# A change to a kernel

A Trainium2 kernel in Tile for eight cores. Each change is traced through the code before it is run; then its result is given, and at the end why.

## The inputs

From the reference program:

~~~python
kernel_name = 'mk_prb_d2_jaxref_r8_20e143'
~~~

The reference program's inputs, by name, type and shape, before any split over the cores:

~~~text
L0_attn_x: bfloat16 [16, 512, 128]
L0_attn_W_kv_down: bfloat16 [128, 128]
L0_attn_W_k_up: bfloat16 [128, 128]
L0_attn_W_v_up: bfloat16 [128, 128]
L0_attn_W_q: bfloat16 [128, 128]
L0_attn_W_q_rope: bfloat16 [128, 32]
L0_attn_W_k_rope: bfloat16 [128, 32]
L0_attn_W_o: bfloat16 [128, 128]
L0_ffn_norm_gamma: bfloat16 [128]
L0_ffn_slot_norm_gamma: bfloat16 [128]
L0_ffn_slot_embeds: bfloat16 [8, 64, 128]
L0_ffn_w1: bfloat16 [8, 128, 512]
L0_ffn_b1: bfloat16 [8, 512]
L0_ffn_w2: bfloat16 [8, 512, 128]
L0_ffn_b2: bfloat16 [8, 128]
L1_attn_w_kv_down: bfloat16 [128, 128]
L1_attn_w_kv_up: bfloat16 [128, 2048]
L1_attn_w_q: bfloat16 [128, 1024]
L1_attn_w_out: bfloat16 [1024, 128]
L1_ffn_gate_w: bfloat16 [16, 128]
L1_ffn_expert_bias: bfloat16 [16]
L1_ffn_w_gate: bfloat16 [16, 128, 128]
L1_ffn_w_up: bfloat16 [16, 128, 128]
L1_ffn_w_down: bfloat16 [16, 128, 128]
L1_ffn_shared_gate_w: bfloat16 [128, 128]
L1_ffn_shared_up_w: bfloat16 [128, 128]
L1_ffn_shared_down_w: bfloat16 [128, 128]
~~~

## The kernel

This version passes the check below. Parts that the changes do not touch are left out, as marked.

~~~python
import numpy as np
import concourse.bass as bass
import concourse.tile as tile
from concourse import mybir
F32 = mybir.dt.float32
F16 = mybir.dt.float16
BF16 = mybir.dt.bfloat16
ALU = mybir.AluOpType
ACT = mybir.ActivationFunctionType
AX = mybir.AxisListType
def input_shard_spec():
    return {"L0_attn_x": (("core_a", "core_b", "hbm"), None, None)}
def _consts():
    import ml_dtypes
    p = np.arange(128)
    c = {}
    c["ident"] = np.eye(128)
    elo = np.zeros((128, 128)); ehi = np.zeros((128, 128))
    elo[p, p % 64] = 1; ehi[p, 64 + p % 64] = 1
    c["elo"] = elo; c["ehi"] = ehi
    r = (p % 64)[:, None]
    col = np.arange(64)[None, :]
# ... lines 23 to 50 left out
    km = np.zeros((128, 4), np.float32)
# ... lines 52 to 59 left out
    cs16 = np.concatenate([np.tile(cos32, (4, 1)), np.tile(sin32, (4, 1))], 1).astype(np.float16)
    return bf, offs, cs16, km
def kernel(tc, ins, outs):
    from contextlib import ExitStack
    nc = tc.nc
    with ExitStack() as es:
# ... lines 66 to 68 left out
        k.I = {n: v[:] for n, v in ins.items()}
        k.out = outs[0][:]
        k.wp = es.enter_context(tc.sbuf_pool(name="w", bufs=1))
        k.sp = es.enter_context(tc.sbuf_pool(name="s", bufs=2))
        k.pp = es.enter_context(tc.sbuf_pool(name="pt", bufs=3))
        k.st_pool = es.enter_context(tc.psum_pool(name="st", bufs=2))
        k.g_pool = es.enter_context(tc.psum_pool(name="g", bufs=1))
        k.run()
SHARED = {"q10": "km0", "q11": "km1", "k10": "ee0", "k11": "ee1", "v10": "rawgu", "y10": "hT", "vy11": "w12",
          "x1": "wkvu", "ln20xl": "ln10xl", "ln21xl": "ln11xl", "rawd": "yT1", "mine": "zz0", "every0": "km0", "every1": "km1", "wTd": "zz1"}
class Kernel:
    def W(self, shape, dt, name):
        return self.wp.tile(shape, dt, name=name, tag=SHARED.get(name, name))
    def G(self, shape=None, dt=F32, tag="s", name=None):
        return self.g_pool.tile(shape or [128, 512], dt, name=name or "g", tag=tag, bufs=3 if tag == "s" else 1)
    def S(self, shape, dt, name, bufs=None):
        return self.sp.tile(shape, dt, name=name, tag=name, bufs=bufs)
    def mm(self, o, l, r, start=True, stop=True):
        return self.nc.tensor.matmul(o, lhsT=l, rhs=r, start=start, stop=stop, skip_group_check=True)
    def copy(self, eng, o, i, mul=None):
        nc = self.nc
        if eng is nc.scalar:
            nc.scalar.copy(o, i) if mul is None else nc.scalar.mul(o, i, mul)
        else:
            eng.tensor_copy(o, i) if mul is None else eng.tensor_scalar(o, i, mul, None, ALU.mult)
    def C(self, k):
        o, n = self.offs[k]
        return self.cb[:, o:o + n]
    def pow_(self, o, i, n, half):
        self.nc.gpsimd.tensor_tensor(o, i, self.powc[:, 8:8 + n] if half else self.powc[:, 0:n], ALU.pow)
    def transposes(self, srcs, o_psum, dt):
        for j, s in enumerate(srcs):
            self.nc.tensor.transpose(o_psum[:, j, :], s, self.id16[:] if dt == F16 else self.C("ident"))
    def load(self, name, shape, src, eng=None, dt=BF16):
        t = self.W(shape, dt, name)
        (eng or self.nc.sync).dma_start(out=t[:], in_=src)
        return t
    def const_loads(self):
        nc, W = self.nc, self.W
        bfc, self.offs, cs16, km = _consts()
        self.bf_d = nc.inline_tensor(bfc, name="cbf")
        self.cs_d = nc.inline_tensor(cs16, name="ccs")
        self.km_d = nc.inline_tensor(km, name="ckm")
        self.id16 = W([128, 128], F16, "id16")
        self.ones16 = W([128, 128], F16, "ones16")
        self.powc = W([128, 16], F32, "powc")
        nc.vector.memset(self.powc[:, 0:8], -0.5)
        nc.vector.memset(self.powc[:, 8:16], 0.5)
        nc.vector.memset(self.ones16[:], 1.0)
        self.hls = [W([128, 4, 128], BF16, f"hl{j}") for j in range(2)]
        for h in self.hls:
            nc.gpsimd.memset(h[:], 0.0)
    def loads(self):
        nc, I, W, load = self.nc, self.I, self.W, self.load
        P = nc.gpsimd
        self.xt = load("xt", [128, 2, 4, 128], I["L0_attn_x"].rearrange("b (p t) d -> p b t d", t=4))
        self.cb = W([128, self.bf_d.shape[1]], BF16, "cb")
        nc.scalar.dma_start(out=self.cb[:], in_=self.bf_d[:])
        self.wkd = load("wkd", [128, 128], I["L0_attn_W_kv_down"])
# ... lines 128 to 133 left out
        self.kmc = load("kmc", [128, 4], self.km_d[:], None, F32)
        self.slot = load("slot", [128, 4, 128], I["L0_ffn_slot_embeds"].rearrange("e s d -> (e s) d").rearrange("(t p) d -> p t d", p=128))
# ... lines 136 to 143 left out
        self.w12 = W([128, 8192], BF16, "w12")
# ... lines 145 to 152 left out
        self.wo0 = load("wo0", [128, 128], I["L0_attn_W_o"])
        self.wkd1 = load("wkd1", [128, 128], I["L1_attn_w_kv_down"])
        self.wkvu = load("wkvu", [128, 2048], I["L1_attn_w_kv_up"])
# ... lines 156 to 160 left out
        for nm, k, sk in (("g", "w_gate", "shared_gate_w"), ("u", "w_up", "shared_up_w"), ("d", "w_down", "shared_down_w")):
# ... lines 162 to 168 left out
    def prep_l0(self):
        nc, W, G, mm = self.nc, self.W, self.G, self.mm
        V, P = nc.vector, nc.gpsimd
        V.tensor_copy(self.id16[:], self.C("ident"))
        gp = G([128, 1, 128], BF16)
        self.transposes([self.wkd[:]], gp, BF16)
        wkT = W([128, 128], BF16, "wkT")
        V.tensor_copy(wkT[:], gp[:, 0, :])
        rsw = W([128, 4, 32], BF16, "rsw")
        for src, o in ((self.wqr, 0), (self.wkr, 2)):
            P.tensor_copy(rsw[:, o, :], src[:])
            P.tensor_copy(rsw[:, o + 1, 0:16], src[:, 16:32])
            P.tensor_copy(rsw[:, o + 1, 16:32], src[:, 0:16])
        g0 = G()
        mm(g0[:, 0:128], wkT[:], self.wku[:])
        mm(g0[:, 256:320], wkT[:], rsw[:, 2:4, :].rearrange("p a b -> p (a b)"))
        mm(g0[:, 128:256], wkT[:], self.wvu[:])
        self.wzq = W([128, 2, 128], F16, "wzq")
        self.wzk = W([128, 2, 128], F16, "wzk")
        V.memset(self.wzq[:], 0.0)
        V.memset(self.wzk[:], 0.0)
        wr = self.wr = W([128, 2, 2, 32], F16, "wr")
        for ab in range(2):
            P.tensor_copy(wr[:, ab, 0, :], rsw[:, ab, :])
        V.tensor_copy(wr[:, :, 1, :], g0[:, 256:320].rearrange("p (a r) -> p a r", a=2))
        P.tensor_copy(self.wzq.rearrange("p z (a r) -> p z a r", a=2)[:, :, :, 32:64], self.wq0.rearrange("p (z a r) -> p z a r", z=2, a=2))
        V.tensor_copy(self.wzk.rearrange("p z (a r) -> p z a r", a=2)[:, :, :, 32:64], g0[:, 0:128].rearrange("p (z a r) -> p z a r", z=2, a=2))
        self.wv0 = W([128, 128], F16, "wv0")
        V.tensor_copy(self.wv0[:], g0[:, 128:256])
    def prep_l1(self):
        nc, W, G, mm = self.nc, self.W, self.G, self.mm
        gp = G([128, 2, 128], BF16)
        self.transposes([self.wkd1[:], self.gwr[:]], gp, BF16)
        wkT1 = W([128, 2, 128], BF16, "wkT1")
        nc.vector.tensor_copy(wkT1[:], gp[:])
        self.gwT = wkT1[:, 1, 0:16]
        self.wkv = W([128, 2048], F16, "wkv")
        for j in range(4):
            g = G()
            mm(g[:], wkT1[:, 0, :], self.wkvu[:, 512 * j:512 * j + 512])
            nc.vector.tensor_copy(self.wkv[:, 512 * j:512 * j + 512], g[:])
    def prep_ffn(self, nm):
        G = self.G
        t = self.W([128, 17, 128], BF16, "wT" + nm)
        for c0 in range(0, 17, 8):
            n = min(8, 17 - c0)
            g = G([128, 8, 128], BF16)
            self.transposes([self.raw[nm][:, c0 + j, :] for j in range(n)], g, BF16)
            self.nc.vector.tensor_copy(t[:, c0:c0 + n, :], g[:, 0:n, :])
        self.wT[nm] = t
    def layernorm(self, src, want_rms, pfx):
        nc, W = self.nc, self.W
        V, P = nc.vector, nc.gpsimd
        mv = W([128, 4, 2], F32, pfx + "mv")
        for t in range(4):
            stt = self.S([128, 6], F32, "bst", 4)
            V.bn_stats(stt[:], src[:, t, :])
            V.bn_aggr(mv[:, t, :], stt[:])
        ve = W([128, 4], F32, pfx + "ve")
        V.tensor_scalar(ve[:], mv[:, :, 1], 1e-5, None, ALU.add)
        rstd = W([128, 4], F32, pfx + "rstd")
        self.pow_(rstd[:], ve[:], 4, False)
        xl = W([128, 4, 128], F16, pfx + "xl")
        for t in range(4):
            V.tensor_scalar(xl[:, t, :], src[:, t, :], mv[:, t, 0:1], rstd[:, t:t + 1], ALU.subtract, ALU.mult)
        if not want_rms:
            return xl, None
        n2 = W([128, 4], F32, pfx + "n2")
        P.tensor_tensor(n2[:], mv[:, :, 1], rstd[:], ALU.mult)
        P.tensor_tensor(n2[:], n2[:], rstd[:], ALU.mult)
        P.tensor_scalar(n2[:], n2[:], 128.0, None, ALU.mult)
        n1 = W([128, 4], F32, pfx + "n1")
        self.pow_(n1[:], n2[:], 4, True)
        V.tensor_scalar(n1[:], n1[:], 1e-12, None, ALU.max)
        sc = W([128, 4], F32, pfx + "sc")
        V.reciprocal(sc[:], n1[:])
        xr = W([128, 4, 128], F16, pfx + "xr")
        for t in range(4):
            P.tensor_scalar(xr[:, t, :], xl[:, t, :], sc[:, t:t + 1], float(128 ** 0.5), ALU.mult, ALU.mult)
        return xl, xr
    def transposed(self, src, name, eng, natural):
        g = self.G([128, 4, 128], F16)
        self.transposes([src[:, t, :] for t in range(4)], g, F16)
        o = self.W([128, 512], F16, name)
        if natural:
            self.copy(eng, o.rearrange("d (p t) -> d t p", t=4), g[:])
        else:
            self.copy(eng, o[:], g.rearrange("d t p -> d (t p)"))
        return o
    def slots_norm(self):
        nc, W = self.nc, self.W
        V, P = nc.vector, nc.gpsimd
        smv = W([128, 4, 2], F32, "smv")
        for t in range(4):
            stt = self.S([128, 6], F32, "bst", 4)
            V.bn_stats(stt[:], self.slot[:, t, :])
            V.bn_aggr(smv[:, t, :], stt[:])
        sn2 = W([128, 4], F32, "sn2")
        P.tensor_tensor(sn2[:], smv[:, :, 0], smv[:, :, 0], ALU.mult)
        P.tensor_tensor(sn2[:], sn2[:], smv[:, :, 1], ALU.add)
        P.tensor_scalar(sn2[:], sn2[:], 128.0, None, ALU.mult)
        sn1 = W([128, 4], F32, "sn1")
        self.pow_(sn1[:], sn2[:], 4, True)
        V.tensor_scalar(sn1[:], sn1[:], 1e-12, None, ALU.max)
        sni = W([128, 4], F32, "sni")
        V.reciprocal(sni[:], sn1[:])
        snh = W([128, 4, 128], F16, "snh")
        for t in range(4):
            V.tensor_scalar(snh[:, t, :], self.slot[:, t, :], sni[:, t:t + 1], None, ALU.mult)
        gamf = self.gamf = W([128, 2], F32, "gamf")
        V.tensor_copy(gamf[:], self.gam[:])
        gg = W([128, 1], F32, "gg")
        V.scalar_tensor_tensor(gg[:], gamf[:, 0:1], float(128 ** 0.5), gamf[:, 1:2], ALU.mult, ALU.mult)
        gsn = self.G([128, 4, 128], F16)
        self.transposes([snh[:, t, :] for t in range(4)], gsn, F16)
        self.snT = W([128, 512], F16, "snT")
        V.tensor_scalar(self.snT[:], gsn.rearrange("p t q -> p (t q)"), gg[:], None, ALU.mult)
    def rope(self):
        W, V = self.W, self.nc.vector
        gA, gB = self.G(), self.G()
        for b in range(2):
            for ab, g in ((0, gA), (1, gB)):
                self.mm(g[64 * b:64 * b + 64, :], self.wr[:, ab].rearrange("p a r -> p (a r)"), self.xlT[b][:])
        ra = W([128, 512], F16, "ra")
        rb = W([128, 512], F16, "rb")
        self.rp = W([128, 512], F16, "rope")
        V.tensor_tensor(ra[:], gA[:], self.cs[:, 0:512], ALU.mult)
        V.tensor_tensor(rb[:], gB[:], self.cs[:, 512:1024], ALU.mult)
        V.tensor_tensor(self.rp[:], ra[:], rb[:], ALU.add)
    def l0_proj(self, b):
        W, V, mm = self.W, self.nc.vector, self.mm
        zz = W([128, 2, 2, 512], F16, f"zz{b}")
        km = W([128, 2, 4, 512], F16, f"km{b}")
        v = W([128, 4, 16, 9], F16, f"v0{b}")
        self.nc.gpsimd.memset(v[:, :, :, 8:9], 1.0)
        for z in range(2):
            for s, w in enumerate((self.wzq, self.wzk)):
                g = self.G()
                mm(g[:], w[:, z, :], self.xlT[b][:], True, False)
                mm(g[:], self.C("place")[:, 128 * (2 * b + s):128 * (2 * b + s) + 128], self.rp[:], False, True)
                V.tensor_copy(zz[:, z, s, :], g[:])
            for i in range(4):
                V.tensor_scalar(km[:, z, i, :], zz[:, z, 1, :], self.kmc[:, i:i + 1], None, ALU.mult)
            if z == 0:
                g = self.G()
                for t in range(4):
                    mm(g[:, 128 * t:128 * t + 128], self.xlT[b][:, 128 * t:128 * t + 128], self.wv0[:])
                V.tensor_copy(v[:, :, :, 0:8], g.rearrange("p (t h d) -> p t h d", t=4, h=16))
        return zz, km, v
    def att_max(self, M, q, k, i):
        mm, V, C = self.mm, self.nc.vector, self.C
        for qb in (3, 2, 1, 0):
            n = 128 * (qb + 1)
            for a in range(2):
                r = slice(64 * a, 64 * a + 64)
                g = self.G(tag="s", name="S")
                mm(g[:, 0:n], q[r, 128 * qb:128 * qb + 128], k[r, 0:n], True, False)
                mm(g[:, n - 128:n - 64], C("elo")[r, :], C("m0")[r, :], False, False)
                mm(g[:, n - 64:n], C("ehi")[r, :], C("mt")[r, :], False, True)
                V.tensor_reduce(M[:, qb, 2 * i + a:2 * i + a + 1], g[:, 0:n], AX.X, ALU.max, negate=True)
            yield
    def att_mT(self, M):
        P = self.nc.gpsimd
        self.hi = getattr(self, "hi", 0) + 1
        hl = self.hls[self.hi % 2]
        V = self.nc.vector
# ... lines 335 to 342 left out
    def att_exp(self, q, k, i, mT, scale):
        mm, C = self.mm, self.C
        dt = F16 if mT is not None else BF16
        pt = self.pp.tile([128, 2, 10, 128], dt, name="pt", tag="pt")
        for base, parts in ((0, ((0, 0),)), (4, ((1, 0), (3, 384))), (8, ((2, 0),))):
            st = self.st_pool.tile([128, 2, 512], F32, name="st", tag="st")
# ... lines 349 to 374 left out
    PB = (0, 4, 8, 7)
    def pv(self, o, pt, a, vt, h, first):
        for qb in range(4):
            for kb in range(qb + 1):
                self.mm(o[:, qb, :], pt[:, a, self.PB[kb] + qb - kb, :], vt[:, kb, h, :], first, qb == 3 and kb == 3)
                first = False
    def l0_attn(self, b, zz, km, v, safe, z):
        if z == 0:
            self.ys[b] = self.W([128, 4, 16, 8], F16, f"y0{b}")
        y = self.ys[b]
        prev = None
        mT = None
        if safe:
            M = self.S([128, 4, 8], F32, "M")
            for i in range(4):
                for _ in self.att_max(M, zz[:, z, 0, :], km[:, z, i, :], i):
                    yield
            mT = self.att_mT(M)
        for i in range(4):
            for c, pt in enumerate(self.att_exp(zz[:, z, 0, :], km[:, z, i, :], i, mT, float(40 ** -0.5))):
                if prev and c < 2:
                    self.l0_pv(b, y, v, prev, c)
                yield
            prev = (pt, z, i)
        for a in range(2):
            self.l0_pv(b, y, v, prev, a)
            yield
    def l0_pv(self, b, y, v, prev, a):
        V = self.nc.vector
        pt, z, i = prev
        if i == 0 and a == 0:
            self.acc0 = self.G([128, 4, 8, 9], tag="acc", name="acc0")
        acc = self.acc0
        self.pv(acc[:, :, 4 * a + i, :], pt, a, v, 8 * z + 4 * a + i, i == 0 and a == 0)
        if i == 3 and a == 1:
            rc = self.RC[:, 2 * b + z]
            V.reciprocal(rc, acc[:, :, :, 8:9])
            V.tensor_tensor(y[:, :, 8 * z:8 * z + 8, :], acc[:, :, :, 0:8], rc.to_broadcast([128, 4, 8, 8]), ALU.mult)
    def moe_dispatch(self, b):
        W, G, mm = self.W, self.G, self.mm
        V, A = self.nc.vector, self.nc.scalar
        xrT, xr, snT = self.xrT[b], self.xr[b], self.snT
        nm = W([128, 4], F16, f"nm{b}")
        ncx = W([128, 4], F16, f"nc{b}")
        for t in range(4):
            g = G()
            mm(g[:], xrT[:, 128 * t:128 * t + 128], snT[:])
            V.tensor_reduce(nm[:, t:t + 1], g[:], AX.X, ALU.max, negate=True)
            g = G()
            mm(g[:], snT[:, 128 * t:128 * t + 128], xrT[:])
            V.tensor_reduce(ncx[:, t:t + 1], g[:], AX.X, ALU.max, negate=True)
            yield
        ee = W([128, 2, 4, 512], F16, f"ee{b}")
        self.ee[b] = ee
        for t in range(4):
            for l, r, neg, o in ((xrT, snT, ncx, 0), (snT, xrT, nm, 1)):
                g = G()
                mm(g[:], l[:, 128 * t:128 * t + 128], r[:], True, False)
                for j in range(4):
                    mm(g[:, 128 * j:128 * j + 128], neg[:, j:j + 1].to_broadcast([128, 128]), self.id16[:], False, j == 3)
                self.exps.append(A.activation(ee[:, o, t, :], g[:], ACT.Exp))
            yield
        gc = G([128, 4])
        for j in range(4):
            for t in range(4):
                mm(gc[:, j:j + 1], ee[:, 0, t, 128 * j:128 * j + 128], self.ones16[:, 0:1], j == 0 and t == 0, t == 3)
        rc = self.S([128, 4], F16, "rcd")
        V.reciprocal(rc[:], gc[:])
        gs, gb = G(), G()
        for t in range(4):
            mm(gs[:], xr[:, t, :], ee[:, 0, t, :], t == 0, t == 3)
        for j in range(4):
            mm(gb[:, 128 * j:128 * j + 128], rc[:, j:j + 1].to_broadcast([128, 128]), self.id16[:], j == 0, j == 3)
        gsb = self.S([128, 512], F32, "gsb", 1)
        V.tensor_scalar(gsb[:], gs[:], self.gamf[:, 0:1], None, ALU.mult)
        V.tensor_tensor(self.slT[:, b, :], gsb[:], gb[:], ALU.mult)
        yield
    def moe_h(self, b):
        for c in range(4):
            g = self.G()
            self.mm(g[:], self.b1p[:, 128 * c:128 * c + 128], self.C("esel"), True, False)
            for e in range(8):
                self.mm(g[:, 64 * e:64 * e + 64], self.w1[:, e, 128 * c:128 * c + 128], self.slT[:, b, 64 * e:64 * e + 64], False, e == 7)
            ge = self.nc.scalar.activation(self.hT[:, c, b, :], g[:], ACT.Gelu)
            if not self.gelus:
                self.after(ge, *self.exps)
            self.gelus.append(ge)
            yield
    def moe_eo(self, b):
        g = self.G([128, 4, 128])
        for a in range(2):
            for j in range(4):
                e = 2 * j + a
                yield
                for c in range(4):
                    self.mm(g[64 * a:64 * a + 64, j, :], self.hT[:, c, b, 64 * e:64 * e + 64], self.w2[:, 4 * e + c, :], c == 0, c == 3)
        self.nc.vector.tensor_tensor(self.eo[:, b, :, 0:128], g[:], self.b2bc[:], ALU.add)
    def l0_out(self, b):
        V, mm = self.nc.vector, self.mm
        y, e2, x1 = self.ys[b], self.ee[b][:, 1], self.x1
        g = self.G([128, 4, 128], F16)
        self.transposes([y[:, t].rearrange("p h d -> p (h d)") for t in range(4)], g, F16)
        yT = self.W([128, 512], F16, f"yT0{b}")
        V.tensor_copy(yT[:], g.rearrange("d t p -> d (t p)"))
        yTs = yT.rearrange("d (p t) -> d t p", t=4)
        yield
        for tp in range(2):
            g = self.G([128, 2, 256])
            ga = self.G([128, 2, 128])
            for k in range(2):
                t = 2 * tp + k
                for j in range(4):
                    mm(g[:, k, 0:129], e2[:, j, 128 * t:128 * t + 128], self.eo[:, b, j, :], j == 0, j == 3)
                mm(ga[:, k, :], yTs[:, t, :], self.wo0[:])
            rc = self.S([128, 2], F32, "rco")
            V.reciprocal(rc[:], g[:, :, 128])
            for k in range(2):
                t = 2 * tp + k
                V.scalar_tensor_tensor(x1[:, b, t, :], g[:, k, 0:128], rc[:, k:k + 1], self.xt[:, b, t, :], ALU.mult, ALU.add)
            V.tensor_tensor(x1[:, b, 2 * tp:2 * tp + 2, :], x1[:, b, 2 * tp:2 * tp + 2, :], ga[:], ALU.add)
            yield
    def ln2(self, b):
        l, _ = self.layernorm(self.x1[:, b], False, f"ln2{b}")
        yield
        g = self.G([128, 4, 128], F16)
        self.transposes([l[:, t, :] for t in range(4)], g, F16)
        self.nc.vector.tensor_copy(self.xn1T[:, b].rearrange("d (p t) -> d t p", t=4), g[:])
        yield
    def routing(self, b):
        nc, S = self.nc, self.S
        V, A, P = nc.vector, nc.scalar, nc.gpsimd
        xs = self.xn1T[:, b].rearrange("d (p t) -> d t p", t=4)
        g = self.G([128, 4, 16])
        for t in range(4):
            self.mm(g[:, t, :], xs[:, t, :], self.gwT)
        s = S([128, 4, 16], F32, "rs")
        self.after(A.activation(s[:], g[:], ACT.Exp, scale=-1.0), *self.gelus[-1:])
        yield
        V.tensor_scalar(s[:], s[:], 1.0, None, ALU.add)
        V.reciprocal(s[:], s[:])
        se = S([128, 4, 16], F32, "rse")
        V.tensor_tensor(se[:], s[:], self.ebias[:].unsqueeze(1).to_broadcast([128, 4, 16]), ALU.add)
        mr = S([128, 4, 16], F32, "rmr")
        for t in range(4):
            m8 = S([128, 8], F32, "m8")
            V.max(m8[:], se[:, t, :])
            V.match_replace(mr[:, t, :], m8[:], se[:, t, :], -1e30)
            if t % 2:
                yield
        V.tensor_tensor(mr[:], mr[:], se[:], ALU.not_equal)
        V.tensor_tensor(s[:], s[:], mr[:], ALU.mult)
        sm = S([128, 4], F32, "rsm")
        V.tensor_reduce(sm[:], s[:], AX.X, ALU.add)
        V.reciprocal(sm[:], sm[:])
        cw = S([128, 4, 16], F16, "rcw")
        V.scalar_tensor_tensor(cw[:], s[:], 2.826, sm[:].unsqueeze(2).to_broadcast([128, 4, 16]), ALU.mult, ALU.mult)
        yield
        gt = self.G([128, 4, 128], F16)
        for t in range(4):
            nc.tensor.transpose(gt[0:16, t, :], cw[:, t, :], self.id16[:])
        cT = S([16, 512], F16, "rcT")
        V.tensor_copy(cT.rearrange("e (p t) -> e t p", t=4), gt[0:16])
        nc.sync.dma_start(out=self.cd[b], in_=cT[:])
    def scale_inputs(self, b, hh):
        nc = self.nc
        t = self.xc[b][hh] = self.pp.tile([128, 8, 512], F16, name="cbc", tag="cbc", bufs=4)
        nc.sync.dma_start(out=t[:], in_=self.cd[b][8 * hh:8 * hh + 8, :].partition_broadcast(128))
        for e in range(8):
            nc.gpsimd.tensor_tensor(t[:, e, :], t[:, e, :], self.xn1T[:, b], ALU.mult)
            yield
    def l1_proj(self, b):
        W, mm, A = self.W, self.mm, self.nc.scalar
        x = self.xn1T[:, b]
        q = W([128, 8, 512], F16, f"q1{b}")
        k = W([128, 8, 512], F16, f"k1{b}")
        if b == 0:
            v = W([128, 4, 16, 65], F16, "v10")
            y = W([128, 4, 16, 64], F16, "y10")
        else:
            vy = W([128, 8256], F16, "vy11")
            v = vy[:, 0:4160].rearrange("p (t h d) -> p t h d", t=4, h=16)
            y = vy[:, 4160:8256].rearrange("p (t h d) -> p t h d", t=4, h=16)
        self.nc.gpsimd.memset(v[:, :, :, 64:65], 1.0)
        V = self.nc.vector
        self.qkvy[b] = (q, k, v, y)
        for p in range(8):
            g = self.G()
            mm(g[:], self.wq1[:, 128 * p:128 * p + 128], x)
            self.copy(A, q[:, p, :], g[:], 0.125)
            g = self.G()
            mm(g[:], self.wkv[:, 128 * p:128 * p + 128], x)
            self.copy(V if p % 2 else A, k[:, p, :], g[:])
            yield
        for t in range(4):
            for hh in range(2):
                g = self.G()
                mm(g[:], x[:, 128 * t:128 * t + 128], self.wkv[:, 1024 + 512 * hh:1536 + 512 * hh])
                self.copy(V if hh else A, v[:, t, 8 * hh:8 * hh + 8, 0:64], g.rearrange("p (h d) -> p h d", d=64))
            yield
    def l1_max(self, b, gr):
        q, k, v, y = self.qkvy[b]
        M = self.S([128, 4, 8], F32, "M")
        for i in range(4):
            p = 4 * gr + i
            yield from self.att_max(M, q[:, p, :], k[:, p, :], i)
        self.mTs[b, gr] = self.att_mT(M)
        yield
    def l1_exp(self, b, gr):
        q, k, v, y = self.qkvy[b]
        mT = self.mTs[b, gr]
        for i in range(4):
            p = 4 * gr + i
            for c, pt in enumerate(self.att_exp(q[:, p, :], k[:, p, :], i, mT, 1.0)):
                if self.prev and c < 2:
                    self.l1_pv(c)
                yield
            self.prev = (pt, b, p)
    def l1_pv(self, a):
        V, A = self.nc.vector, self.nc.scalar
        pt, b, p = self.prev
        q, k, v, y = self.qkvy[b]
        h = 2 * p + a
        acc = self.G([128, 4, 65], tag="acc", name="acc")
        self.pv(acc, pt, a, v, h, True)
        rc = self.S([128, 4, 1], F32, "rc1", 4)
        V.reciprocal(rc[:], acc[:, :, 64:65])
        if a:
            for t in range(4):
                A.activation(y[:, t, h, :], acc[:, t, 0:64], ACT.Copy, scale=rc[:, t, :])
        else:
            V.tensor_tensor(y[:, :, h, :], acc[:, :, 0:64], rc[:].to_broadcast([128, 4, 64]), ALU.mult)
    def l1_out(self, b):
        nc, mm = self.nc, self.mm
        y = self.qkvy[b][3].rearrange("p t h d -> p t (h d)")
        yT = self.W([128, 8, 512], F16, "yT1")
        for t in range(4):
            g = self.G([128, 8, 128], F16)
            self.transposes([y[:, t, 128 * c:128 * c + 128] for c in range(8)], g, F16)
            self.copy(nc.scalar if t % 2 else nc.vector, yT[:, :, 128 * t:128 * t + 128], g[:])
            yield
        go = self.G([128, 4, 128])
        yield
        yTs = yT.rearrange("d c (p t) -> d c t p", t=4)
        for t in range(4):
            for c in range(8):
                mm(go[:, t, :], yTs[:, c, t, :], self.wo1[:, c, :], c == 0, c == 7)
            yield
        nc.vector.tensor_tensor(self.x1[:, b], self.x1[:, b], go[:], ALU.add)
    def ffn(self, b):
        mm, V, A = self.mm, self.nc.vector, self.nc.scalar
        x = self.xn1T[:, b]
        acc = self.G([128, 4, 128], tag="acc", name="accf")
# ... lines 627 to 631 left out
        for e in range(17):
            if e % 3 < 2:
                st = self.st_pool.tile([128, 2, 512], F32, name="stf", tag="st")
# ... lines 635 to 653 left out
    def stage_a(self, safe):
        nc, W = self.nc, self.W
        self.loads()
        self.xl, self.xr, self.xlT, self.xrT = [], [], [], []
        self.exps, self.gelus = [], []
        self.ys, self.ee, self.qkvy, self.mTs = {}, {}, {}, {}
        self.prep_l0()
        for b in range(2):
            l, r = self.layernorm(self.xt[:, b], True, f"ln1{b}")
            self.xl.append(l)
            self.xr.append(r)
            self.xlT.append(self.transposed(l, f"xlT{b}", nc.scalar, True))
        self.rope()
        pr0 = self.l0_proj(0)
        pr1 = self.l0_proj(1)
        self.slots_norm()
        for b in range(2):
            self.xrT.append(self.transposed(self.xr[b], f"xrT{b}", nc.vector, False))
        self.slT = W([128, 2, 512], F16, "slT")
        self.hT = W([128, 4, 2, 512], F16, "hT")
        self.eo = W([128, 2, 4, 129], F16, "eo")
        nc.gpsimd.memset(self.eo[:, :, :, 128:129], 1.0)
        weave, seq, call = self.weave, self.seq, self.call
        weave((seq(self.moe_dispatch(0), self.moe_dispatch(1)), 2, 200), (self.l0_attn(0, *pr0, safe, 0), 1))
        with self.prio(300):
            weave((self.moe_h(0), 1))
        with self.prio(600):
            weave((self.moe_h(1), 1))
        weave((self.l0_attn(0, *pr0, safe, 1), 2), (seq(self.moe_eo(0), self.moe_eo(1)), 1, 300))
        for nm in "gu":
            self.prep_ffn(nm)
        self.prep_l1()
        self.x1 = W([128, 2, 4, 128], F32, "x1")
        weave((seq(self.l0_attn(1, *pr1, safe, 0), self.l0_attn(1, *pr1, safe, 1)), 2), (seq(self.l0_out(0), self.ln2(0), self.l1_proj(0)), 2, 400), (self.routing(0), -14))
        weave((self.l1_max(0, 0), 1))
        self.prep_ffn("d")
        self.prev = None
        weave((seq(self.l1_exp(0, 0), self.l1_exp(0, 1)), 1),
              (self.l1_max(0, 1), 2),
              (seq(self.l0_out(1), self.ln2(1)), 1, 2000), (seq(self.l1_proj(1), self.l1_max(1, 0)), -8), (self.routing(1), -10))
        def scaled(b):
            self.xc[b] = []
            for hh in range(2):
                self.xc[b].append(None)
                yield from self.scale_inputs(b, hh)
        weave((seq(self.l1_exp(1, 0), self.l1_exp(1, 1)), 1), (self.l1_max(1, 1), 2), (scaled(0), 1), (self.l1_out(0), -4), (scaled(1), -12))
        for a in range(2):
            self.l1_pv(a)
    def weave(self, *specs):
        live = [[sp[0], sp[1], sp[2] if len(sp) > 2 else 0] for sp in specs]
        while live:
            for e in list(live):
                if e[1] < 0:
                    e[1] = e[1] + 1 or 1
                    continue
                for _ in range(e[1]):
                    with self.prio(e[2]):
                        done = next(e[0], "end") == "end"
                    if done:
                        live.remove(e)
                        break
    def prio(self, n):
        from contextlib import nullcontext
        return self.tc.high_priority(offset=n) if n else nullcontext()
    def after(self, inst, *firsts):
        for f in firsts:
            self.tc.add_manual_dep(inst.ins, f.ins.name, mybir.DependencyInfo(mybir.DependencyClass.NoSync, mybir.DependencyReason.DATA), reason="ACT table")
    @staticmethod
    def seq(*gens):
        for g in gens:
            yield from g
    @staticmethod
    def call(*fs):
        for f, *a in fs:
            f(*a)
            yield
    def check_flag(self):
        W, V = self.W, self.nc.vector
        mx = W([128, 2], F32, "flmx")
# ... lines 733 to 744 left out
    def run(self):
        nc, tc, W = self.nc, self.tc, self.W
        self.const_loads()
        self.wT, self.xc = {}, {}
        self.RC = W([128, 4, 4, 8, 1], F32, "RC")
        self.xn1T = W([128, 2, 512], F16, "xn1T")
        self.cd = [nc.dram_tensor(f"cd{b}", [16, 512], F16)[:] for b in range(2)]
        self.stage_a(False)
        self.mine = W([128, 2, 4, 128], BF16, "mine")
        self.weave((self.ffn(0), 1), (self.l1_out(1), 1))
        self.weave((self.ffn(1), 1))
        ev = [W([128, 8, 512], BF16, f"every{b}") for b in range(2)]
        with tc.collective(replica_groups=[list(range(8))], shared_outs=[e[:] for e in ev], sems=2) as cc:
            for b in range(2):
                cc.remote_dma_broadcast_einops(ev[b][:], self.mine[:, b].rearrange("p t d -> p (t d)"), remote_sem=cc.sems[b], repeat="R p f -> S p R f")
            for b in range(2):
                cc.wait_inc(cc.sems[b], 16, acquire=[ev[b][:]])
                nc.sync.dma_start(out=self.out.rearrange("(r c) (p t) d -> c p r (t d)", c=2, t=4)[b], in_=ev[b][:])
FLAG_AT = 127.5
~~~

## The check

Each version is built for the chip and then run in the instruction-level simulator with its race detector on. The run must end, and the outputs must be finite and agree with the reference within bounds. A version can fail by a data race, a semaphore race, a deadlock, NaN or inf, wrong values, a read of memory that it has not written, or a refusal by the build. The simulator fills memory that was never written with NaN and refuses most reads of bytes that still belong to an earlier tile. Tile gives a tile its slot at its first write; tiles of one tag take their slots in the order in which the code first writes them, while other ready work may be reordered; a deadlock over slots is found when the kernel is built.

## Change 1, to the kernel above

~~~diff
--- before.py
+++ after.py
@@ -75,12 +75,15 @@
         k.g_pool = es.enter_context(tc.psum_pool(name="g", bufs=1))
         k.run()
 SHARED = {"q10": "km0", "q11": "km1", "k10": "ee0", "k11": "ee1", "v10": "rawgu", "y10": "hT", "vy11": "w12",
-          "x1": "wkvu", "ln20xl": "ln10xl", "ln21xl": "ln11xl", "rawd": "yT1", "mine": "zz0", "every0": "km0", "every1": "km1", "wTd": "zz1"}
+          "x1": "wkvu", "ln20xl": "ln10xl", "ln21xl": "ln10xr", "rawd": "yT1", "mine": "zz0", "every0": "km0", "every1": "km1", "wTd": "zz1"}
 class Kernel:
     def W(self, shape, dt, name):
         return self.wp.tile(shape, dt, name=name, tag=SHARED.get(name, name))
     def G(self, shape=None, dt=F32, tag="s", name=None):
-        return self.g_pool.tile(shape or [128, 512], dt, name=name or "g", tag=tag, bufs=3 if tag == "s" else 1)
+        return self.g_pool.tile(shape or [128, 512], dt, name=name or "g", tag=tag, bufs=2 if tag == "s" else 1)
+    def heat(self, tile, n, start=False):
+        for _ in range(n):
+            self.mm(tile[:, 288:512], self.ones16[:], self.hot[:], start, False)
     def S(self, shape, dt, name, bufs=None):
         return self.sp.tile(shape, dt, name=name, tag=name, bufs=bufs)
     def mm(self, o, l, r, start=True, stop=True):
@@ -115,6 +118,9 @@
         nc.vector.memset(self.powc[:, 0:8], -0.5)
         nc.vector.memset(self.powc[:, 8:16], 0.5)
         nc.vector.memset(self.ones16[:], 1.0)
+        self.hot = W([128, 224], F16, "hot")
+        nc.gpsimd.memset(self.hot[:], 0.5)
+        self.heat(self.G(tag="acc", name="heat"), 60, True)
         self.hls = [W([128, 4, 128], BF16, f"hl{j}") for j in range(2)]
         for h in self.hls:
             nc.gpsimd.memset(h[:], 0.0)
@@ -197,14 +203,15 @@
         V.tensor_copy(self.wv0[:], g0[:, 128:256])
     def prep_l1(self):
         nc, W, G, mm = self.nc, self.W, self.G, self.mm
-        gp = G([128, 2, 128], BF16)
+        gp = G([128, 2, 128], BF16, tag="c")
         self.transposes([self.wkd1[:], self.gwr[:]], gp, BF16)
         wkT1 = W([128, 2, 128], BF16, "wkT1")
         nc.vector.tensor_copy(wkT1[:], gp[:])
         self.gwT = wkT1[:, 1, 0:16]
         self.wkv = W([128, 2048], F16, "wkv")
         for j in range(4):
-            g = G()
+            yield
+            g = G(tag="c")
             mm(g[:], wkT1[:, 0, :], self.wkvu[:, 512 * j:512 * j + 512])
             nc.vector.tensor_copy(self.wkv[:, 512 * j:512 * j + 512], g[:])
     def prep_ffn(self, nm):
@@ -212,18 +219,49 @@
         t = self.W([128, 17, 128], BF16, "wT" + nm)
         for c0 in range(0, 17, 8):
             n = min(8, 17 - c0)
-            g = G([128, 8, 128], BF16)
+            g = G([128, 8, 128], BF16, tag="c")
             self.transposes([self.raw[nm][:, c0 + j, :] for j in range(n)], g, BF16)
             self.nc.vector.tensor_copy(t[:, c0:c0 + n, :], g[:, 0:n, :])
-        self.wT[nm] = t
-    def layernorm(self, src, want_rms, pfx):
+            self.wT[nm] = t
+            yield
+    def stats(self, mv, srcs):
+        V = self.nc.vector
+        for t, src in enumerate(srcs):
+            stt = self.S([128, 6], F32, "bst", 4)
+            V.bn_stats(stt[:], src)
+            V.bn_aggr(mv[:, t, :], stt[:])
+    def norm_in(self):
         nc, W = self.nc, self.W
-        V, P = nc.vector, nc.gpsimd
+        V, P, A = nc.vector, nc.gpsimd, nc.scalar
+        mv = W([128, 8, 2], F32, "lmv")
+        sq = W([128, 16], F32, "lsq")
+        rstd = W([128, 8], F32, "lrstd")
+        xl = W([128, 2, 4, 128], F16, "ln10xl")
+        for b in range(2):
+            bs = slice(4 * b, 4 * b + 4)
+            self.stats(mv[:, bs], [self.xt[:, b, t, :] for t in range(4)])
+            V.tensor_scalar(sq[:, bs], mv[:, bs, 1], 1e-5, None, ALU.add)
+            A.activation(sq[:, bs], sq[:, bs], ACT.Sqrt)
+            V.reciprocal(rstd[:, bs], sq[:, bs])
+            for t in range(4):
+                V.tensor_scalar(xl[:, b, t, :], self.xt[:, b, t, :], mv[:, 4 * b + t, 0:1], rstd[:, 4 * b + t:4 * b + t + 1], ALU.subtract, ALU.mult)
+            self.xlT.append(self.transposed(xl[:, b], f"xlT{b}", A, True))
+        A.activation(sq[:, 8:16], mv[:, :, 1], ACT.Sqrt, scale=128.0)
+        n1 = W([128, 8], F32, "ln1")
+        P.tensor_tensor(n1[:], sq[:, 8:16], rstd[:], ALU.mult)
+        sc = W([128, 8], F32, "lsc")
+        V.tensor_scalar(sc[:], n1[:], 1e-12, None, ALU.max)
+        V.reciprocal(sc[:], sc[:])
+        xr = W([128, 2, 4, 128], F16, "ln10xr")
+        for b in range(2):
+            for t in range(4):
+                P.tensor_scalar(xr[:, b, t, :], xl[:, b, t, :], sc[:, 4 * b + t:4 * b + t + 1], float(128 ** 0.5), ALU.mult, ALU.mult)
+        self.xr = [xr[:, b] for b in range(2)]
+    def layernorm(self, src, pfx):
+        nc, W = self.nc, self.W
+        V = nc.vector
         mv = W([128, 4, 2], F32, pfx + "mv")
-        for t in range(4):
-            stt = self.S([128, 6], F32, "bst", 4)
-            V.bn_stats(stt[:], src[:, t, :])
-            V.bn_aggr(mv[:, t, :], stt[:])
+        self.stats(mv, [src[:, t, :] for t in range(4)])
         ve = W([128, 4], F32, pfx + "ve")
         V.tensor_scalar(ve[:], mv[:, :, 1], 1e-5, None, ALU.add)
         rstd = W([128, 4], F32, pfx + "rstd")
@@ -231,23 +269,9 @@
         xl = W([128, 4, 128], F16, pfx + "xl")
         for t in range(4):
             V.tensor_scalar(xl[:, t, :], src[:, t, :], mv[:, t, 0:1], rstd[:, t:t + 1], ALU.subtract, ALU.mult)
-        if not want_rms:
-            return xl, None
-        n2 = W([128, 4], F32, pfx + "n2")
-        P.tensor_tensor(n2[:], mv[:, :, 1], rstd[:], ALU.mult)
-        P.tensor_tensor(n2[:], n2[:], rstd[:], ALU.mult)
-        P.tensor_scalar(n2[:], n2[:], 128.0, None, ALU.mult)
-        n1 = W([128, 4], F32, pfx + "n1")
-        self.pow_(n1[:], n2[:], 4, True)
-        V.tensor_scalar(n1[:], n1[:], 1e-12, None, ALU.max)
-        sc = W([128, 4], F32, pfx + "sc")
-        V.reciprocal(sc[:], n1[:])
-        xr = W([128, 4, 128], F16, pfx + "xr")
-        for t in range(4):
-            P.tensor_scalar(xr[:, t, :], xl[:, t, :], sc[:, t:t + 1], float(128 ** 0.5), ALU.mult, ALU.mult)
-        return xl, xr
+        return xl
     def transposed(self, src, name, eng, natural):
-        g = self.G([128, 4, 128], F16)
+        g = self.G([128, 4, 128], F16, tag="c")
         self.transposes([src[:, t, :] for t in range(4)], g, F16)
         o = self.W([128, 512], F16, name)
         if natural:
@@ -255,23 +279,24 @@
         else:
             self.copy(eng, o[:], g.rearrange("d t p -> d (t p)"))
         return o
+    def slots_stats(self):
+        nc, W = self.nc, self.W
+        P, A = nc.gpsimd, nc.scalar
+        smv = W([128, 4, 2], F32, "smv")
+        self.stats(smv, [self.slot[:, t, :] for t in range(4)])
+        sn2 = W([128, 4], F32, "sn2")
+        P.tensor_tensor(sn2[:], smv[:, :, 0], smv[:, :, 0], ALU.mult)
+        P.tensor_tensor(sn2[:], sn2[:], smv[:, :, 1], ALU.add)
+        self.sni = W([128, 4], F32, "sni")
+        last = A.activation(self.sni[:], sn2[:], ACT.Sqrt, scale=128.0)
+        warm = W([128, 1], F32, "warm")
+        self.after(A.activation(warm[:], self.powc[:, 0:1], ACT.Exp), last)
     def slots_norm(self):
         nc, W = self.nc, self.W
         V, P = nc.vector, nc.gpsimd
-        smv = W([128, 4, 2], F32, "smv")
-        for t in range(4):
-            stt = self.S([128, 6], F32, "bst", 4)
-            V.bn_stats(stt[:], self.slot[:, t, :])
-            V.bn_aggr(smv[:, t, :], stt[:])
-        sn2 = W([128, 4], F32, "sn2")
-        P.tensor_tensor(sn2[:], smv[:, :, 0], smv[:, :, 0], ALU.mult)
-        P.tensor_tensor(sn2[:], sn2[:], smv[:, :, 1], ALU.add)
-        P.tensor_scalar(sn2[:], sn2[:], 128.0, None, ALU.mult)
-        sn1 = W([128, 4], F32, "sn1")
-        self.pow_(sn1[:], sn2[:], 4, True)
-        V.tensor_scalar(sn1[:], sn1[:], 1e-12, None, ALU.max)
-        sni = W([128, 4], F32, "sni")
-        V.reciprocal(sni[:], sn1[:])
+        sni = self.sni
+        V.tensor_scalar(sni[:], sni[:], 1e-12, None, ALU.max)
+        V.reciprocal(sni[:], sni[:])
         snh = W([128, 4, 128], F16, "snh")
         for t in range(4):
             V.tensor_scalar(snh[:, t, :], self.slot[:, t, :], sni[:, t:t + 1], None, ALU.mult)
@@ -279,7 +304,7 @@
         V.tensor_copy(gamf[:], self.gam[:])
         gg = W([128, 1], F32, "gg")
         V.scalar_tensor_tensor(gg[:], gamf[:, 0:1], float(128 ** 0.5), gamf[:, 1:2], ALU.mult, ALU.mult)
-        gsn = self.G([128, 4, 128], F16)
+        gsn = self.G([128, 4, 128], F16, tag="c")
         self.transposes([snh[:, t, :] for t in range(4)], gsn, F16)
         self.snT = W([128, 512], F16, "snT")
         V.tensor_scalar(self.snT[:], gsn.rearrange("p t q -> p (t q)"), gg[:], None, ALU.mult)
@@ -296,25 +321,27 @@
         V.tensor_tensor(rb[:], gB[:], self.cs[:, 512:1024], ALU.mult)
         V.tensor_tensor(self.rp[:], ra[:], rb[:], ALU.add)
     def l0_proj(self, b):
-        W, V, mm = self.W, self.nc.vector, self.mm
+        W, V, A, P, mm = self.W, self.nc.vector, self.nc.scalar, self.nc.gpsimd, self.mm
         zz = W([128, 2, 2, 512], F16, f"zz{b}")
         km = W([128, 2, 4, 512], F16, f"km{b}")
         v = W([128, 4, 16, 9], F16, f"v0{b}")
-        self.nc.gpsimd.memset(v[:, :, :, 8:9], 1.0)
+        P.memset(v[:, :, :, 8:9], 1.0)
+        self.pr[b] = (zz, km, v)
         for z in range(2):
-            for s, w in enumerate((self.wzq, self.wzk)):
+            for s, w in ((1, self.wzk), (0, self.wzq)):
                 g = self.G()
                 mm(g[:], w[:, z, :], self.xlT[b][:], True, False)
                 mm(g[:], self.C("place")[:, 128 * (2 * b + s):128 * (2 * b + s) + 128], self.rp[:], False, True)
-                V.tensor_copy(zz[:, z, s, :], g[:])
+                self.copy(V if s or b else A, zz[:, z, s, :], g[:])
+                yield
             for i in range(4):
-                V.tensor_scalar(km[:, z, i, :], zz[:, z, 1, :], self.kmc[:, i:i + 1], None, ALU.mult)
+                (P if b else V).tensor_scalar(km[:, z, i, :], zz[:, z, 1, :], self.kmc[:, i:i + 1], 0.0 if b else None, ALU.mult, *([ALU.add] if b else []))
             if z == 0:
                 g = self.G()
                 for t in range(4):
                     mm(g[:, 128 * t:128 * t + 128], self.xlT[b][:, 128 * t:128 * t + 128], self.wv0[:])
                 V.tensor_copy(v[:, :, :, 0:8], g.rearrange("p (t h d) -> p t h d", t=4, h=16))
-        return zz, km, v
+                yield
     def att_max(self, M, q, k, i):
         mm, V, C = self.mm, self.nc.vector, self.C
         for qb in (3, 2, 1, 0):
@@ -403,17 +430,18 @@
         V = self.nc.vector
         pt, z, i = prev
         if i == 0 and a == 0:
-            self.acc0 = self.G([128, 4, 8, 9], tag="acc", name="acc0")
-        acc = self.acc0
+            self.acc0 = self.G(tag="acc", name="acc0")
+        acc = self.acc0[:, 0:288].rearrange("p (t h d) -> p t h d", t=4, h=8)
         self.pv(acc[:, :, 4 * a + i, :], pt, a, v, 8 * z + 4 * a + i, i == 0 and a == 0)
+        self.heat(self.acc0, 2)
         if i == 3 and a == 1:
             rc = self.RC[:, 2 * b + z]
             V.reciprocal(rc, acc[:, :, :, 8:9])
             V.tensor_tensor(y[:, :, 8 * z:8 * z + 8, :], acc[:, :, :, 0:8], rc.to_broadcast([128, 4, 8, 8]), ALU.mult)
-    def moe_dispatch(self, b):
+    def moe_max(self, b):
         W, G, mm = self.W, self.G, self.mm
-        V, A = self.nc.vector, self.nc.scalar
-        xrT, xr, snT = self.xrT[b], self.xr[b], self.snT
+        V = self.nc.vector
+        xrT, snT = self.xrT[b], self.snT
         nm = W([128, 4], F16, f"nm{b}")
         ncx = W([128, 4], F16, f"nc{b}")
         for t in range(4):
@@ -424,6 +452,12 @@
             mm(g[:], snT[:, 128 * t:128 * t + 128], xrT[:])
             V.tensor_reduce(ncx[:, t:t + 1], g[:], AX.X, ALU.max, negate=True)
             yield
+        self.mx[b] = (nm, ncx)
+    def moe_exp(self, b):
+        W, G, mm = self.W, self.G, self.mm
+        V, A = self.nc.vector, self.nc.scalar
+        xrT, xr, snT = self.xrT[b], self.xr[b], self.snT
+        nm, ncx = self.mx[b]
         ee = W([128, 2, 4, 512], F16, f"ee{b}")
         self.ee[b] = ee
         for t in range(4):
@@ -434,7 +468,7 @@
                     mm(g[:, 128 * j:128 * j + 128], neg[:, j:j + 1].to_broadcast([128, 128]), self.id16[:], False, j == 3)
                 self.exps.append(A.activation(ee[:, o, t, :], g[:], ACT.Exp))
             yield
-        gc = G([128, 4])
+        gc = G([128, 4], tag="c")
         for j in range(4):
             for t in range(4):
                 mm(gc[:, j:j + 1], ee[:, 0, t, 128 * j:128 * j + 128], self.ones16[:, 0:1], j == 0 and t == 0, t == 3)
@@ -461,7 +495,7 @@
             self.gelus.append(ge)
             yield
     def moe_eo(self, b):
-        g = self.G([128, 4, 128])
+        g = self.G([128, 4, 128], tag="c")
         for a in range(2):
             for j in range(4):
                 e = 2 * j + a
@@ -472,31 +506,32 @@
     def l0_out(self, b):
         V, mm = self.nc.vector, self.mm
         y, e2, x1 = self.ys[b], self.ee[b][:, 1], self.x1
-        g = self.G([128, 4, 128], F16)
+        g = self.G([128, 4, 128], F16, tag="c")
         self.transposes([y[:, t].rearrange("p h d -> p (h d)") for t in range(4)], g, F16)
         yT = self.W([128, 512], F16, f"yT0{b}")
         V.tensor_copy(yT[:], g.rearrange("d t p -> d (t p)"))
         yTs = yT.rearrange("d (p t) -> d t p", t=4)
         yield
-        for tp in range(2):
-            g = self.G([128, 2, 256])
-            ga = self.G([128, 2, 128])
-            for k in range(2):
-                t = 2 * tp + k
+        ga = self.G([128, 4, 128], tag="c")
+        for t in range(4):
+            mm(ga[:, t, :], yTs[:, t, :], self.wo0[:])
+        V.tensor_tensor(x1[:, b], self.xt[:, b], ga[:], ALU.add)
+        yield
+        for ts in ((0, 1, 2), (3,)):
+            g = self.G([128, 3, 129], tag="c")
+            for k, t in enumerate(ts):
                 for j in range(4):
-                    mm(g[:, k, 0:129], e2[:, j, 128 * t:128 * t + 128], self.eo[:, b, j, :], j == 0, j == 3)
-                mm(ga[:, k, :], yTs[:, t, :], self.wo0[:])
-            rc = self.S([128, 2], F32, "rco")
-            V.reciprocal(rc[:], g[:, :, 128])
-            for k in range(2):
-                t = 2 * tp + k
-                V.scalar_tensor_tensor(x1[:, b, t, :], g[:, k, 0:128], rc[:, k:k + 1], self.xt[:, b, t, :], ALU.mult, ALU.add)
-            V.tensor_tensor(x1[:, b, 2 * tp:2 * tp + 2, :], x1[:, b, 2 * tp:2 * tp + 2, :], ga[:], ALU.add)
+                    mm(g[:, k, :], e2[:, j, 128 * t:128 * t + 128], self.eo[:, b, j, :], j == 0, j == 3)
+            n = len(ts)
+            rc = self.S([128, 3], F32, "rco")
+            V.reciprocal(rc[:, 0:n], g[:, 0:n, 128])
+            for k, t in enumerate(ts):
+                V.scalar_tensor_tensor(x1[:, b, t, :], g[:, k, 0:128], rc[:, k:k + 1], x1[:, b, t, :], ALU.mult, ALU.add)
             yield
     def ln2(self, b):
-        l, _ = self.layernorm(self.x1[:, b], False, f"ln2{b}")
-        yield
-        g = self.G([128, 4, 128], F16)
+        l = self.layernorm(self.x1[:, b], f"ln2{b}")
+        yield
+        g = self.G([128, 4, 128], F16, tag="c")
         self.transposes([l[:, t, :] for t in range(4)], g, F16)
         self.nc.vector.tensor_copy(self.xn1T[:, b].rearrange("d (p t) -> d t p", t=4), g[:])
         yield
@@ -504,7 +539,7 @@
         nc, S = self.nc, self.S
         V, A, P = nc.vector, nc.scalar, nc.gpsimd
         xs = self.xn1T[:, b].rearrange("d (p t) -> d t p", t=4)
-        g = self.G([128, 4, 16])
+        g = self.G([128, 4, 16], tag="c")
         for t in range(4):
             self.mm(g[:, t, :], xs[:, t, :], self.gwT)
         s = S([128, 4, 16], F32, "rs")
@@ -529,7 +564,7 @@
         cw = S([128, 4, 16], F16, "rcw")
         V.scalar_tensor_tensor(cw[:], s[:], 2.826, sm[:].unsqueeze(2).to_broadcast([128, 4, 16]), ALU.mult, ALU.mult)
         yield
-        gt = self.G([128, 4, 128], F16)
+        gt = self.G([128, 4, 128], F16, tag="c")
         for t in range(4):
             nc.tensor.transpose(gt[0:16, t, :], cw[:, t, :], self.id16[:])
         cT = S([16, 512], F16, "rcT")
@@ -561,7 +596,7 @@
             g = self.G()
             mm(g[:], self.wq1[:, 128 * p:128 * p + 128], x)
             self.copy(A, q[:, p, :], g[:], 0.125)
-            g = self.G()
+            g = self.G(tag="c" if p % 2 and b == 0 else "s")
             mm(g[:], self.wkv[:, 128 * p:128 * p + 128], x)
             self.copy(V if p % 2 else A, k[:, p, :], g[:])
             yield
@@ -608,11 +643,11 @@
         y = self.qkvy[b][3].rearrange("p t h d -> p t (h d)")
         yT = self.W([128, 8, 512], F16, "yT1")
         for t in range(4):
-            g = self.G([128, 8, 128], F16)
+            g = self.G([128, 8, 128], F16, tag="c")
             self.transposes([y[:, t, 128 * c:128 * c + 128] for c in range(8)], g, F16)
             self.copy(nc.scalar if t % 2 else nc.vector, yT[:, :, 128 * t:128 * t + 128], g[:])
             yield
-        go = self.G([128, 4, 128])
+        go = self.G([128, 4, 128], tag="c")
         yield
         yTs = yT.rearrange("d c (p t) -> d c t p", t=4)
         for t in range(4):
@@ -657,15 +692,13 @@
         self.xl, self.xr, self.xlT, self.xrT = [], [], [], []
         self.exps, self.gelus = [], []
         self.ys, self.ee, self.qkvy, self.mTs = {}, {}, {}, {}
+        self.pr, self.mx = {}, {}
         self.prep_l0()
-        for b in range(2):
-            l, r = self.layernorm(self.xt[:, b], True, f"ln1{b}")
-            self.xl.append(l)
-            self.xr.append(r)
-            self.xlT.append(self.transposed(l, f"xlT{b}", nc.scalar, True))
+        self.norm_in()
+        self.slots_stats()
         self.rope()
-        pr0 = self.l0_proj(0)
-        pr1 = self.l0_proj(1)
+        weave, seq = self.weave, self.seq
+        weave((self.l0_proj(0), 1))
         self.slots_norm()
         for b in range(2):
             self.xrT.append(self.transposed(self.xr[b], f"xrT{b}", nc.vector, False))
@@ -673,30 +706,31 @@
         self.hT = W([128, 4, 2, 512], F16, "hT")
         self.eo = W([128, 2, 4, 129], F16, "eo")
         nc.gpsimd.memset(self.eo[:, :, :, 128:129], 1.0)
-        weave, seq, call = self.weave, self.seq, self.call
-        weave((seq(self.moe_dispatch(0), self.moe_dispatch(1)), 2, 200), (self.l0_attn(0, *pr0, safe, 0), 1))
+        def l0_both(b):
+            for z in range(2):
+                yield from self.l0_attn(b, *self.pr[b], safe, z)
+        weave((seq(self.moe_max(0), self.moe_max(1), self.moe_exp(0), self.moe_exp(1)), 2, 200), (l0_both(0), 3))
+        weave((self.l0_proj(1), 1))
+        weave((seq(self.prep_l1(), self.prep_ffn("g"), self.prep_ffn("u")), 1))
         with self.prio(300):
             weave((self.moe_h(0), 1))
         with self.prio(600):
             weave((self.moe_h(1), 1))
-        weave((self.l0_attn(0, *pr0, safe, 1), 2), (seq(self.moe_eo(0), self.moe_eo(1)), 1, 300))
-        for nm in "gu":
-            self.prep_ffn(nm)
-        self.prep_l1()
+            weave((seq(self.moe_eo(0), self.moe_eo(1)), 1))
         self.x1 = W([128, 2, 4, 128], F32, "x1")
-        weave((seq(self.l0_attn(1, *pr1, safe, 0), self.l0_attn(1, *pr1, safe, 1)), 2), (seq(self.l0_out(0), self.ln2(0), self.l1_proj(0)), 2, 400), (self.routing(0), -14))
-        weave((self.l1_max(0, 0), 1))
-        self.prep_ffn("d")
+        weave((l0_both(1), 2), (seq(self.l0_out(0), self.ln2(0), self.l1_proj(0)), 2, 400), (self.routing(0), -14))
+        weave((seq(self.l1_max(0, 0), self.l1_max(0, 1)), 1))
+        weave((seq(self.l0_out(1), self.ln2(1)), 1, 2000))
+        weave((self.prep_ffn("d"), 1))
         self.prev = None
-        weave((seq(self.l1_exp(0, 0), self.l1_exp(0, 1)), 1),
-              (self.l1_max(0, 1), 2),
-              (seq(self.l0_out(1), self.ln2(1)), 1, 2000), (seq(self.l1_proj(1), self.l1_max(1, 0)), -8), (self.routing(1), -10))
+        weave((self.l1_proj(1), 1))
+        weave((seq(self.l1_exp(0, 0), self.l1_exp(0, 1)), 1, 200), (self.routing(1), -2), (seq(self.l1_max(1, 0), self.l1_max(1, 1)), 2))
         def scaled(b):
             self.xc[b] = []
             for hh in range(2):
                 self.xc[b].append(None)
                 yield from self.scale_inputs(b, hh)
-        weave((seq(self.l1_exp(1, 0), self.l1_exp(1, 1)), 1), (self.l1_max(1, 1), 2), (scaled(0), 1), (self.l1_out(0), -4), (scaled(1), -12))
+        weave((seq(self.l1_exp(1, 0), self.l1_exp(1, 1)), 1), (scaled(0), 1), (self.l1_out(0), -4), (scaled(1), -12))
         for a in range(2):
             self.l1_pv(a)
     def weave(self, *specs):
~~~

### Trace

1. The hunks in order, without judgement.
- SHARED: `ln21xl` moves to tag `ln10xr`. `G`: tag "s" goes from 3 to 2 buffers. New `heat` writes columns 288:512 of a PSUM tile.
- const_loads: new `hot` [128,224] F16 and 60 heats into an "acc" tile.
- prep_l1 and prep_ffn become generators and use PSUM tag "c".
- stats, norm_in and layernorm: both input norms share tiles, with Sqrt on ScalarE.
- transposed, slots_stats and slots_norm: tag "c"; `sni` moves to self.
- l0_proj: a generator with new engines, storing `self.pr[b]`.
- l0_pv: `acc0` is a whole bank plus heat. moe_dispatch splits into moe_max and moe_exp.
- moe_eo, l0_out, ln2, routing, l1_proj and l1_out: tag "c"; l0_out regrouped as 3+1.
- stage_a: the weaves are reordered.

2. PSUM space. `st` has 2 buffers of [128,2,512] F32, which is 4 banks. In pool g, "s" has 2, "acc" 1 and "c" 1, so 4 more. The total is 8, the chip's count. Every "c" shape fits 2 KiB: [128,8,128] 16-bit is 2048 B, [128,4,128] F32 is 2048 B, [128,3,129] F32 is 1548 B. SBUF growth is at most the 448 B of `hot`; the doubled ln10xl and ln10xr replace two per-batch pairs.

3. Does any printed code hold three "s" tiles at once? rope holds gA and gB. moe_exp holds gs and gb, with gc moved to "c". prep_l0 uses gp, which drains before g0 is needed. att_max and l1_proj use one at a time. While gs and gb wait, gb needs `rc`, which comes from gc in "c", so no third "s" tile is required. The part of ffn that may use "s" is left out and is not guessed at.

4. Is a "c" tile held while its own completion depends on the next "c" tile? moe_eo keeps g across yields, but it is woven alone, and its rest needs only hT and w2. l1_out's `go` spans yields, in the last weave beside l1_exp(1) and scaled, and later beside ffn(0); none of their printed lines takes "c". All others fill and evacuate within one step. In the l0_both(1) weave, l0_out, ln2, odd l1_proj trips and routing share "c", each tile ending in its own step, so they queue without a cycle.

5. Heat. `self.heat(self.G(tag="acc", name="heat"), 60, True)` reads ones16 and hot, both memset above it. Moving width 224 equals 512-288. Each has start=True, and nothing reads the tile. In l0_pv the first pv matmul (i=0, a=0) has start=True; by the Trainium skill's PSUM page this clears the written bits of the whole bank in its quadrants. Heat then runs with start=False on columns whose bits are clear: it overwrites, sets the bits, and later adds 64 per trip.

6. Could heat disturb the attention sums? Its columns start at 288; acc covers 4*8*9=288 columns, 0 to 287. Bits are per column, so the acc columns keep theirs. No later start=True falls in the tile, because the flag is `i == 0 and a == 0`. The last two heats precede `V.reciprocal` in code, a PE write against a VectorE read of one bank. Tile serializes two engines on one bank of a tensor, so there is no collision. PE against PE keeps queue order, so heat cannot slip ahead of the clearing matmul.

7. norm_in. `sq[:, bs]` becomes sqrt(var+1e-5) and rstd its reciprocal; `sq[:, 8:16]` is sqrt(128*var), and times rstd gives the old sqrt(128*var*rstd²). For b=1, `4 * b + t` runs over 4..7, inside mv's 8. xlT is appended twice; self.xr gets two slices. slots_stats gives sqrt(128*(mean²+var)), the same quantity as before; slots_norm then clamps and inverts. Variances are non-negative. The skill measures sqrt at 58 ULP, far under F16 rounding. The `warm` Exp has a manual edge from the last Sqrt, both on ScalarE, with no edge back.

8. Shared SBUF tags. ln10xl is last read by the transposes and the xr multiply; ln20xl follows in ln2(0). ln10xr is read by transposed and by moe_exp's `xr[:, t, :]`; ln21xl comes in ln2(1), much later. x1 replaces wkvu only after prep_l1's generator is exhausted. v10 replaces rawgu after prep_ffn g and u. wTd replaces zz1 after l0_both(1). k11 replaces ee1 after l0_out(1). vy11 replaces w12 after moe_eo. y10 replaces hT likewise. yT1 follows prep_ffn("d").

9. l0_proj. `self.pr[b]` is set on the first trip, before l0_both(b) looks it up. s=1 runs first and km uses zz[:, z, 1], so the source is written. For b=1, GpSimd reads zz and km, both SBUF, as mult by kmc and add 0.0; the values are unchanged. ScalarE evacuates the b=0 query tile from PSUM, which it may read.

10. l0_out. ga gives x1 = xt + attention for all four t, then scalar_tensor_tensor adds g*rc to x1. The trip (0,1,2) fills columns 0..386. Each k group ends (j=3) before the next start clears the bits; data stays. Trip (3,) uses k=0, n=1, and rc[:, 0:1]. Each VectorE instruction has one PSUM tensor operand.

11. Weave delays. routing(0) with -14 waits 14 rounds; l0_out takes 4 yields and ln2 2, so xn1T[:,0] is coded by about round 4 and gwT earlier still. routing(1) with -2 follows ln2(1), which ran in its own weave. l1_out(0) with -4 starts in round 5; the last pv of batch 0 is coded in rounds 1 and 2 of l1_exp(1,0). scaled(0) and scaled(1) read cd after both routings.

12. The max results. l1_max(0,0) and l1_max(0,1) now both finish before l1_exp(0). l1_max(1,0) has 17 steps at 2 per round, so `self.mTs[1, 0]` is coded near round 9, while l1_exp(0,0) reads mTs[0,0] until round 12. Three results therefore overlap in code order, where two did before. Does that overwrite or block? If the result is a pool tile with two slots, the third write waits for the reads of mTs[0,0]. Those reads need st, pt and acc, none of them "s", so they proceed and the slot frees.

13. Step 12 has one gap: `hls[self.hi % 2]` has two persistent buffers, and if one were itself the returned result, the third call would overwrite it. hl is [128,4,128], zeroed and indexed by hi, but what att_mT returns is in left-out lines. The printed lines show no fault, and this stays a doubt.

14. Stale callers: layernorm now takes two arguments and its printed caller is ln2. `call` and the old local pr0 and pr1 are unused. check_flag is not called by run.

15. Weighing: no printed line gives a certain failure. The riskiest new access is heat into the live acc0 bank; it closes by `self.acc0[:, 0:288]` against `tile[:, 288:512]` and the single start flag. The remaining doubt is the third overlapping max result of steps 12 and 13, which would show as wrong values or a slot cycle. The forecast is that the version should pass.

Verdict before the run: it passes the check (chance of passing: 75 in 100).

### Result

The version passed the check.

## Why change 1 passed

A near version deadlocked:

~~~text
concourse.bass_interp.DeadlockException: Deadlock detected!
Tile vy11_2107 (needed by I-2108, InstMemset from kernel.py::585) is waiting for a slot of tag 'w12' of pool 'w' (bufs=1); all of that tag's slots are held by w12_151.
Tile v10_1338 (needed by I-1340, InstMemset from kernel.py::585) is waiting for a slot of tag 'rawgu' of pool 'w' (bufs=1); all of that tag's slots are held by rawgu_168.
If the tiles on a line above must be live at the same time, raise bufs= for their tag or give some of them another tag.
Core 0, ins I-296, InstActivation from kernel.py::287 deadlocked waiting for instruction I-297, InstActivation from kernel.py::287 to start in instruction I-296
[cut]
~~~

From that version to this one:

~~~diff
--- before.py
+++ after.py
@@ -82,4 +82,7 @@
     def G(self, shape=None, dt=F32, tag="s", name=None):
         return self.g_pool.tile(shape or [128, 512], dt, name=name or "g", tag=tag, bufs=2 if tag == "s" else 1)
+    def heat(self, tile, n, start=False):
+        for _ in range(n):
+            self.mm(tile[:, 288:512], self.ones16[:], self.hot[:], start, False)
     def S(self, shape, dt, name, bufs=None):
         return self.sp.tile(shape, dt, name=name, tag=name, bufs=bufs)
@@ -116,4 +119,7 @@
         nc.vector.memset(self.powc[:, 8:16], 0.5)
         nc.vector.memset(self.ones16[:], 1.0)
+        self.hot = W([128, 224], F16, "hot")
+        nc.gpsimd.memset(self.hot[:], 0.5)
+        self.heat(self.G(tag="acc", name="heat"), 60, True)
         self.hls = [W([128, 4, 128], BF16, f"hl{j}") for j in range(2)]
         for h in self.hls:
@@ -283,7 +289,7 @@
         P.tensor_tensor(sn2[:], sn2[:], smv[:, :, 1], ALU.add)
         self.sni = W([128, 4], F32, "sni")
-        A.activation(self.sni[:], sn2[:], ACT.Sqrt, scale=128.0)
+        last = A.activation(self.sni[:], sn2[:], ACT.Sqrt, scale=128.0)
         warm = W([128, 1], F32, "warm")
-        self.after(A.activation(warm[:], self.powc[:, 0:1], ACT.Exp), A.activation(warm[:], self.sni[:, 0:1], ACT.Sqrt))
+        self.after(A.activation(warm[:], self.powc[:, 0:1], ACT.Exp), last)
     def slots_norm(self):
         nc, W = self.nc, self.W
@@ -425,7 +431,8 @@
         pt, z, i = prev
         if i == 0 and a == 0:
-            self.acc0 = self.G([128, 4, 8, 9], tag="acc", name="acc0")
-        acc = self.acc0
+            self.acc0 = self.G(tag="acc", name="acc0")
+        acc = self.acc0[:, 0:288].rearrange("p (t h d) -> p t h d", t=4, h=8)
         self.pv(acc[:, :, 4 * a + i, :], pt, a, v, 8 * z + 4 * a + i, i == 0 and a == 0)
+        self.heat(self.acc0, 2)
         if i == 3 and a == 1:
             rc = self.RC[:, 2 * b + z]
~~~

The place that could most easily have broken is the ordering edge in `slots_stats`. `self.after(inst, *firsts)` adds a NoSync edge, so that `inst` is scheduled after each of `firsts`.

The near version wrote `self.after(A.activation(warm[:], self.powc[:, 0:1], ACT.Exp), A.activation(warm[:], self.sni[:, 0:1], ACT.Sqrt))`. Python evaluates arguments left to right, so the Exp was traced first (likely I-296) and the Sqrt second (likely I-297). Both write `warm`, so Tile's write-after-write tracking makes the Sqrt wait for the Exp, while the manual edge has the Exp scheduled after the Sqrt: a cycle.

The message names half of it: I-296 waits for I-297 to start, both activations from one line. The return wait is not named and follows from the code. The slot lines for `w12` and `rawgu` are likely consequences of work stuck behind that pair.

In this version `last = A.activation(self.sni[:], sn2[:], ACT.Sqrt, scale=128.0)` is traced before the Exp, and `last` writes `sni`, not `warm`. The edge points forward, with no return dependency. The deciding rule, that a manual edge must not oppose a tracked data dependency, comes from the code and is consistent with the message. The pass shows nothing about the chip.

The trace in hindsight. The forecast was right. Step 7 decided it: the edge runs from the last Sqrt to the Exp "with no edge back".

Step 4 is false in "its rest needs only hT and w2": `moe_eo` also reads `self.b2bc` in its closing add. Step 9 is false in "GpSimd reads zz and km": it reads `zz` and `self.kmc`, and writes `km`. Neither changes the result.

Steps 12 and 13 rest on left-out lines of `att_mT` and `att_exp`; round 12 assumes three yields per call. Step 4's view of `go` also leans on unseen lines of `att_exp` and `ffn`. The pass settles, for the simulator, that these doubts cause no failure there. Step 15 ranked heat as the riskiest access; the near run points to the edge of step 7.

To carry over. When a change adds a manual ordering edge between two instructions, check the order in which they are traced and whether they write a common tile: an edge that puts the earlier-traced writer after the later one closes a cycle with the tracked write-after-write dependency.
